# A change to a kernel

A Trainium2 kernel in Tile. Each change is traced through the code before it is run; then its result is given, and at the end why.

## The kernel

This version passes the check below.

~~~python
from collections import defaultdict
from contextlib import ExitStack
import concourse.bass as bass
import concourse.tile as tile
from concourse import mybir
from concourse.bass import ts
from concourse.masks import make_identity
from concourse._compat import with_exitstack
FP = mybir.dt.float32
FR = mybir.dt.float32r
AF = mybir.ActivationFunctionType
ALU = mybir.AluOpType
AX = mybir.AxisListType
EPS = 1e-5
BIG = 1e30
P = 128
T = 512
C = 512
DH = 16
H = C // DH
W = DH + 1
NB = T // P
NC = C // P
NG = H // 4
WIDTH = H * W + 32 - W + 1
STEPS = 6
MM = 1.0
TR = 0.15
M1 = 0.27
S_SETS = [[(3, 0, 512)], [(0, 384, 128), (2, 0, 384)], [(1, 0, 256)]]
S_DIAG = [(384, 512), (256, 512), (128, 256)]
ST_SETS = [[(0, 0, 512)], [(3, 0, 128), (1, 128, 384)], [(2, 0, 256)]]
class InOrder:
    def __init__(self, tc, engine):
        self.tc, self.engine = tc, engine
    def __getattr__(self, name):
        f = getattr(self.engine, name)
        def call(*args, **kwargs):
            return self.tc.keep_in_program_order(f(*args, **kwargs))
        return call
class Block:
    def __init__(self, tc, ctx, a):
        self.tc, self.a = tc, a
        nc = self.nc = tc.nc
        self.pe = InOrder(tc, nc.tensor)
        self.dve = InOrder(tc, nc.vector)
        self.act = InOrder(tc, nc.scalar)
        self.pool = InOrder(tc, nc.gpsimd)
        self.sp = InOrder(tc, nc.sync)
        self.B = a["x"].shape[0]
        self.F = a["wd"].shape[0]
        self.NF = self.F // P
        pool = lambda name, **k: ctx.enter_context(tc.tile_pool(name=name, **k))
        self.const = pool("const", bufs=1)
        self.work = pool("work", bufs=2)
        self.small = pool("small", bufs=5)
        self.dram = pool("dram", bufs=1, space=bass.MemoryType.DRAM)
        self.ps_s = pool("ps_s", bufs=1, space=bass.MemoryType.PSUM)
        self.ps_t = pool("ps_t", bufs=1, space=bass.MemoryType.PSUM)
        self.ps_av = pool("ps_av", bufs=1, space=bass.MemoryType.PSUM)
        self.ps_d = pool("ps_d", bufs=3, space=bass.MemoryType.PSUM)
        self.todo = defaultdict(list)
        self.step = 0
        self.exact = False
        for name in "xts xns xnts x1s x2ts ks qs mxs nms pts avs ots ocs rcs wts hts wfs yas xrs pieces".split():
            setattr(self, name, {})
        self.constants()
    def tile(self, shape, tag, bufs=None, pool=None, dtype=FP):
        kw = {} if bufs is None else {"bufs": bufs}
        return (pool or self.work).tile(shape, dtype, tag=tag, name=tag, **kw)
    def psum(self, name):
        return self.ps_d.tile([P, 512], FP, tag="d", name=name)
    def later(self, steps, f, *args):
        self.todo[self.step + steps].append((f, args))
    def constants(self):
        nc, a, con = self.nc, self.a, self.const
        for tb in range(NB):
            self.load_x(0, tb, ("x", "xr")[tb // 2], 2)
        ncol = sum(n for _, n in a["cols"][1])
        cols = con.tile([P, ncol], FP, tag="cols", name="cols")
        self.sp.dma_start(out=cols, in_=a["cols"][0])
        self.col, at = {}, 0
        for name, n in a["cols"][1]:
            self.col[name] = cols[:, at : at + n]
            at += n
        turn = con.tile([P, 2, T], FP, tag="turn", name="turn")
        self.cos, self.sin = turn[:, 0, :], turn[:, 1, :]
        nc.scalar.dma_start(out=turn, in_=a["turn"])
        for half in range(2):
            self.load_w(0, "q", half)
        for tb in range(NB):
            self.load_x(1, tb, "x1", 4)
        for half in range(2):
            self.load_w(0, "k", half)
        self.ident = con.tile([P, P], FP, tag="ident", name="ident")
        make_identity(nc, self.ident)
        self.neghalf = con.tile([P, 1], FP, tag="neghalf", name="neghalf")
        nc.gpsimd.memset(self.neghalf, -0.5)
        self.row = {}
        for name in ("bo", "dscale"):
            self.row[name] = con.tile([P, C], FP, tag=name, name=name)
            nc.scalar.dma_start(out=self.row[name], in_=a[name].partition_broadcast(P))
        self.gh = con.tile([P, self.NF], FP, tag="gh", name="gh")
        self.gu = con.tile([P, self.NF], FP, tag="gu", name="gu")
        self.mask = con.tile([P, 2 * P], FP, tag="mask", name="mask")
        nc.gpsimd.memset(self.mask, 0.0)
        for i in range(2):
            m = self.mask[:, ts(i, P)]
            nc.gpsimd.affine_select(
                out=m, in_=m, compare_op=ALU.is_ge, fill=-BIG, base=0, pattern=[[-1, P]], channel_multiplier=1
            )
        self.v17 = []
        for i in range(2):
            t = con.tile([P, NB, WIDTH], FP, tag=f"v17_{i}", name=f"v17_{i}")
            nc.gpsimd.memset(t, 0.0)
            nc.gpsimd.memset(t[:, :, DH : H * W : W], 1.0)
            self.v17.append(t)
        self.one = con.tile([P, P], FR, tag="one", name="one")
        nc.vector.memset(self.one.bitcast(FP), 1.0)
        self.qd, self.kd, self.od, self.rd = [], [], [], []
        for par in range(2):
            for c in range(NC):
                self.qd.append(self.dram.tile([P, 2, T], FP, tag=f"qd{par}{c}", name="qd"))
                self.kd.append(self.dram.tile([2, P, T], FP, tag=f"kd{par}{c}", name="kd"))
                self.od.append(self.dram.tile([8 * 32, T], FP, tag=f"od{par}{c}", name="od"))
                self.rd.append(self.dram.tile([8, T], FP, tag=f"rd{par}{c}", name="rd"))
        self.wgs = self.dram.tile([self.NF, P, 2, NC, P], FP, tag="wgs", name="wgs")
        self.wds = self.dram.tile([self.F, C], FP, tag="wds", name="wds")
        self.wd = con.tile([P, self.NF, C], FR, tag="wd", name="wd")
        self.xn1 = self.dram.tile([P, NC, T], FP, tag="xn1", name="xn1")
        self.odd = con.tile([P, 2 * self.NF], FP, tag="odd", name="odd")
        self.flag = con.tile([1, 1], mybir.dt.int32, tag="flag", name="flag")
        self.ones = con.tile([P, 1], FP, tag="ones", name="ones")
        nc.vector.memset(self.ones, 1.0)
    def load_checks(self):
        a, n = self.a, 2 * NC * P
        ht = self.tile([P, self.NF, T], "ht", bufs=1).rearrange("p f t -> p (f t)")
        xl = self.tile([P, NC, T], "xntfl", bufs=1).rearrange("p c t -> p (c t)")
        places = [ht[:, ts(i, n)] for i in range(self.NF * T // n)] + [xl[:, ts(i, n)] for i in range(NC * T // n)]
        small = [tag for tag, k in (("oc", 4), ("q2", 3), ("kh", 3), ("kl", 3)) for _ in range(k)]
        self.wgu0, self.wd0 = [], []
        def load(f):
            w = places.pop() if 3 <= f < self.NF - 1 else self.tile([P, n], "wf", bufs=3)
            self.sp.dma_start(out=w, in_=a["wgu"][f].rearrange("p w c j -> p (w c j)"))
            self.wgu0.append(w)
        for f in range(self.NF - 1):
            load(f)
        for f in range(self.NF):
            tag = small.pop()
            w = self.tile([P, C], tag, bufs=4 if tag == "oc" else 3)
            self.sp.dma_start(out=w, in_=a["wd"][ts(f, P), :])
            self.wd0.append(w)
        self.load_last = lambda: load(self.NF - 1)
    def check_weights(self):
        def check(i, w, r):
            self.act.copy(r, w)
            self.dve.scalar_tensor_tensor(w, w, 1.0, r, ALU.mult, ALU.not_equal, accum_out=self.odd[:, i : i + 1])
        def gate_up(f):
            if f == 1:
                self.load_last()
            w = self.wgu0[f]
            check(f, w, self.tile(list(w.shape), "pt", bufs=4, dtype=FR))
        def down(f):
            check(self.NF + f, self.wd0[f], self.wd[:, f, :])
        def total():
            n = self.small.tile([P, 1], FP, tag="ln_ve", name="odd_sum")
            self.dve.reduce_sum(out=n, in_=self.odd, axis=AX.X)
            p = self.psum("pm")
            self.pe.matmul(p[0:1, 0:1], n, self.ones, start=True, stop=True)
            self.dve.tensor_copy(self.flag, p[0:1, 0:1])
        return [lambda f=f, g=g: g(f) for g in (gate_up, down) for f in range(self.NF)] + [total]
    def load_x(self, b, tb, tag="x", bufs=2):
        t = self.tile([P, C], tag, bufs=bufs)
        self.sp.dma_start(out=t, in_=self.a["x"][b, ts(tb, P), :])
        self.xts[b, tb] = t
    def load_w(self, b, name, half):
        t = self.tile([P, NC, C // 2] if name in "qk" else [P, NC // 2, C], "w", bufs=4)
        self.sp.dma_start(out=t, in_=self.a["w" + name][half])
        self.wts[b, name, half] = t
    def load_xn1(self):
        t = self.xnts["a", 1] = self.tile([P, NC, T], "xnta", bufs=1)
        self.sp.dma_start(out=t, in_=self.xn1)
    def stats(self, src):
        st = self.small.tile([P, 6], FP, tag="ln_st", name="ln_st")
        mv = self.small.tile([P, 2], FP, tag="ln_mv", name="ln_mv")
        ve = self.small.tile([P, 1], FP, tag="ln_ve", name="ln_ve")
        rstd = self.small.tile([P, 1], FP, tag="ln_rstd", name="ln_rstd")
        shift = self.small.tile([P, 1], FP, tag="ln_sh", name="ln_sh")
        self.dve.bn_stats(out=st, in_=src)
        self.dve.bn_aggr(out=mv, in_=st)
        self.dve.tensor_scalar_add(ve, mv[:, 1:2], EPS)
        self.pool.tensor_tensor(rstd, ve, self.neghalf, ALU.pow)
        self.pool.tensor_scalar(shift, mv[:, 0:1], rstd, -1.0, ALU.mult, ALU.mult)
        return rstd, shift
    def scaled(self, out, src, mr):
        self.act.activation(out, src, AF.Identity, bias=mr[1], scale=mr[0])
    def turn(self, tiles, key, tb, to, big):
        st = {}
        def go(c):
            if c == 0:
                st["p"] = self.psum("px")
            self.pe.transpose(st["p"][:, ts(c, P)], tiles[key, tb][:, ts(c, P)], self.ident)
            if c == NC - 1:
                del tiles[key, tb]
                p = st["p"].rearrange("p (c t) -> p c t", c=NC)
                if big == "xntf" and self.exact:
                    if tb == 0:
                        to[key] = [self.tile([P, NC, T], big + i, bufs=1, dtype=FR) for i in ("", "l")]
                    hi, lo = (t[:, :, ts(tb, P)] for t in to[key])
                    self.act.copy(hi, p)
                    self.dve.tensor_tensor(lo, p, hi, ALU.subtract)
                    return
                if tb == 0:
                    to[key] = self.tile([P, self.NF if big == "ht" else NC, T], big, bufs=1)[:, 0:NC, :]
                self.act.copy(to[key][:, :, ts(tb, P)], p)
        return [(TR, lambda c=c: go(c)) for c in range(NC)]
    def product(self, name, n, lhs, rhs, tail, cost=MM):
        st = {}
        def go(i):
            if i == 0:
                st["p"] = self.psum(name)
            self.pe.matmul(st["p"], lhs(i), rhs(i), start=(i == 0), stop=(i == n - 1))
            if i == n - 1:
                tail(st["p"])
        return [(cost, lambda i=i: go(i)) for i in range(n)]
    def norm_1(self, b, tb):
        xt = self.xts.pop((b, tb))
        mr = self.stats(xt)
        def rest():
            xn = self.tile([P, C], "xn", bufs=2)
            self.scaled(xn, xt, mr)
            self.xns[("a", b), tb] = xn
            if tb + 2 < NB:
                self.load_x(b, tb + 2)
        return rest
    def v_block(self, b, tb):
        def tail(p):
            self.act.copy(
                self.v17[b % 2][:, tb, 0 : H * W].rearrange("p (h w) -> p h w", w=W)[:, :, 0:DH],
                p.rearrange("p (h d) -> p h d", d=DH),
            )
        return self.product("pv", NC, lambda c: self.xnts["a", b][:, c, ts(tb, P)], lambda c: self.wts[b, "v", c // 2][:, c % 2, :], tail)
    def fold_bias(self):
        bo = self.row["bo"]
        def tail(p):
            self.dve.tensor_tensor(bo, p, bo, ALU.add)
        return self.product(
            "po",
            NC,
            lambda c: self.col["bv"][:, c : c + 1].to_broadcast([P, P]),
            lambda c: self.wts[-1, "o", c // 2][:, c % 2, :],
            tail,
        )
    def qk_block(self, b, name, c):
        bias = self.col["b" + name]
        st = {}
        def tail(p):
            ya = st["a"] = self.tile([P, T], "ya", bufs=1)
            ys = st["s"] = self.tile([P, T], "ys", bufs=1)
            for h in range(2):
                i, o = slice(64 * h, 64 * h + 64), slice(64 - 64 * h, 128 - 64 * h)
                self.act.activation(ys[o, :], p[i, :], AF.Identity, bias=bias[i, c : c + 1])
            self.dve.scalar_tensor_tensor(ya, p, bias[:, c : c + 1], self.cos, ALU.add, ALU.mult)
            self.pool.tensor_tensor(ys, ys, self.sin, ALU.mult)
        def rest():
            ya, ys = st["a"], st["s"]
            self.dve.tensor_tensor(ya, ya, ys, ALU.add)
            hi, lo = st["y"] = [self.tile([P, T], n, bufs=2, dtype=FR) for n in ("yh", "yl")]
            self.act.copy(hi, ya)
            self.pool.tensor_tensor(lo, ya, hi, ALU.subtract)
        def store():
            i = (b % 2) * NC + c
            for part, y in enumerate(st["y"]):
                if name == "q":
                    d = self.qd[i][:, part, :].rearrange("(h r) t -> h r t", r=DH)
                else:
                    d = self.kd[i][part].rearrange("(h r) t -> h r t", r=DH)
                for h in range(2):
                    self.sp.dma_start(out=d[:, 8 * h : 8 * h + 8, :], in_=y[64 * h : 64 * h + 64, :].bitcast(FP))
        return self.product(
            "p" + name, NC, lambda i: self.wts[b, name, c // 2][:, i, ts(c % 2, P)], lambda i: self.xnts["a", b][:, i, :], tail
        ), rest, store
    def o_block(self, b, tb):
        st = {}
        def tail(p):
            x1 = st["x1"] = self.tile([P, C], "x1", bufs=4)
            self.dve.tensor_tensor(x1, p, self.row["bo"], ALU.add)
            st["mr"] = self.stats(x1)
        def rest_1():
            x1 = self.x1s[b, tb] = st["x1"]
            self.scaled(x1, x1, st["mr"])
            self.pool.tensor_tensor(x1, x1, self.xrs.pop((b, tb)), ALU.add)
            if tb + 2 < NB:
                self.load_xr(b, tb + 2)
        def rest_2():
            st["mr"] = self.stats(st["x1"])
        def rest_3():
            xn = self.tile([P, C], "xn", bufs=2)
            self.scaled(xn, st["x1"], st["mr"])
            self.xns[("f", b), tb] = xn
        return self.product(
            "po", NC, lambda c: self.ocs[b, c][:, ts(tb, P)], lambda c: self.wts[b, "o", c // 2][:, c % 2, :], tail
        ), rest_1, rest_2, rest_3
    def load_xr(self, b, tb):
        t = self.tile([P, C], "xr", bufs=2)
        self.sp.dma_start(out=t, in_=self.a["x"][b, ts(tb, P), :])
        self.xrs[b, tb] = t
    def load_wf(self, b, f):
        if self.exact:
            t = self.tile([P, 2, NC, P], "wf", bufs=3, dtype=FR)
            self.sp.dma_start(out=t.bitcast(FP), in_=self.wgs[f])
        else:
            t = self.tile([P, 2, NC, P], "wf", bufs=3)
            self.sp.dma_start(out=t, in_=self.a["wgu"][f])
        self.wfs[b, f] = t
    def gate_up(self, b, f):
        st = {}
        def tail_g(p):
            st["g"] = p
            sg = st["sg"] = self.tile([P, T], "sg", bufs=2)
            self.act.activation(sg, p, AF.Tanh, scale=self.gh[:, f : f + 1])
            self.dve.scalar_tensor_tensor(sg, sg, 1.0, p, ALU.add, ALU.mult)
        def tail_u(p):
            if f == 0:
                self.hts[b] = self.tile([P, self.NF, T], "ht", bufs=1)
            self.dve.scalar_tensor_tensor(self.hts[b][:, f, :], p, self.gu[:, f : f + 1], st["sg"], ALU.mult, ALU.mult)
        if self.exact:
            x = lambda i: self.xnts["f", b][i % 2][:, i // 2, :]
            w = lambda k: (lambda i: self.wfs[b, f][:, k, i // 2, :])
            g = self.product("pg", 2 * NC, w(0), x, tail_g, M1)
            return g + self.product("pu", 2 * NC, w(1), x, tail_u, M1)
        x = lambda c: self.xnts["f", b][:, c, :]
        g = self.product("pg", NC, lambda c: self.wfs[b, f][:, 0, c, :], x, tail_g)
        u = self.product("pu", NC, lambda c: self.wfs[b, f][:, 1, c, :], x, tail_u)
        return g + u
    def down(self, b, tb):
        st = {}
        def tail(p):
            y = st["y"] = self.tile([P, C], "y", bufs=2)
            self.dve.tensor_tensor(y, p, self.row["dscale"], ALU.mult)
            st["mr"] = self.stats(y)
        def rest():
            y = st["y"]
            self.scaled(y, y, st["mr"])
            self.pool.tensor_tensor(y, y, self.x1s.pop((b, tb)), ALU.add)
        def store():
            self.sp.dma_start(out=self.a["out"][b, ts(tb, P), :], in_=st["y"])
        if self.exact:
            return self.product(
                "pd",
                2 * self.NF,
                lambda i: self.pieces[b, tb, i // 8][i % 2][:, i // 2 % 4, :],
                lambda i: self.wd[:, i // 2, :],
                tail,
                M1,
            ), rest, store
        return self.product(
            "pd", self.NF, lambda f: self.hts[b][:, f, ts(tb, P)], lambda f: self.wd[:, f, :], tail
        ), rest, store
    def split(self, b, tb, k):
        n = min(4, self.NF - 4 * k)
        h = self.hts[b][:, 4 * k : 4 * k + n, ts(tb, P)]
        hi, lo = (self.tile([P, 4, P], i, bufs=2, dtype=FR) for i in ("hh", "hl"))
        self.act.copy(hi[:, 0:n, :], h)
        self.pool.tensor_tensor(lo[:, 0:n, :], h, hi[:, 0:n, :], ALU.subtract)
        self.pieces[b, tb, k] = hi, lo
    @staticmethod
    def merge(items, f, after, key=None):
        items.append(("after", after, f, key))
    @staticmethod
    def laid(items):
        out, waiting = [], []
        for item in items:
            if item[0] == "after":
                waiting.append([*item[1:]])
                continue
            if item[0] == "need":
                for w in [w for w in waiting if w[2] == item[1]]:
                    out.append((0, w[1]))
                    waiting.remove(w)
                continue
            out.append(item)
            for w in waiting:
                w[0] -= item[0]
            for w in [w for w in waiting if w[0] <= 0]:
                out.append((0, w[1]))
                waiting.remove(w)
        return out + [(0, w[1]) for w in waiting]
    def dense(self, b):
        L = []
        nxt, old = b + 1 < self.B, b >= 1
        o, bn = b - 1, b + 1
        do = lambda f, *args: L.append((0, lambda: f(*args)))
        def qk(name, c):
            items, rest, store = self.qk_block(bn, name, c)
            L.extend(items)
            self.merge(L, rest, 3)
            self.merge(L, store, 5.5)
        if nxt:
            for tb in range(NB):
                L += self.v_block(bn, tb)
            for c in range(NC):
                if c < 2:
                    do(self.load_w, o, "o", c)
                qk("q", c)
                if c % 2:
                    do(self.load_w, bn, "k", c // 2)
        elif b < self.B:
            L.append((28 * MM, lambda: None))
        if not nxt:
            for half in range(2):
                do(self.load_w, o, "o", half)
        later = []
        if old:
            do(self.load_xr, o, 0)
            do(self.load_xr, o, 1)
            for tb in range(NB):
                items, *rests = self.o_block(o, tb)
                L += items
                for r, k in zip(rests, (3.5, 6.5, 9.5)):
                    if r is rests[2] and tb >= 2:
                        later.append(r)
                    else:
                        self.merge(L, r, k, ("f", tb))
        for c in range(NC):
            if old:
                if c < 2:
                    do(self.load_wf, o, c)
                L.append(("need", ("f", c)))
                L += self.turn(self.xns, ("f", o), c, self.xnts, "xntf")
                if c < 2:
                    self.merge(L, later[c], 5, ("f", c + 2))
            if nxt:
                qk("k", c)
        return L
    def load_group(self, n):
        b, g = divmod(n, NG)
        i, rows = (b % 2) * NC + g // 2, slice(64 * (g % 2), 64 * (g % 2) + 64)
        q = self.tile([P, T], "q2", bufs=3, dtype=FR)
        self.sp.dma_start(out=q.bitcast(FP), in_=self.qd[i][rows, :, :].rearrange("r i t -> (r i) t"))
        ks = []
        for part, tag in enumerate(("kh", "kl")):
            t = self.tile([P, T], tag, bufs=3, dtype=FR)
            k = self.kd[i][part, rows, :].unsqueeze(1).to_broadcast([64, 2, T])
            self.sp.dma_start(out=t.bitcast(FP), in_=k)
            ks.append(t)
        self.qs[n], self.ks[n] = q, ks
    def scores(self, n, m, i):
        third, pair = divmod(i, 2)
        ps = pm = None
        todo = []
        if 0 <= n < self.B * NG:
            ps = self.ps_t.tile([P, 2, T], FP, tag="st", name="st")
            q, ks, mx = self.qs[n], self.ks[n], self.mxs[n]
            for jj in range(2):
                j = 32 * (2 * pair + jj)
                r, r2 = slice(j, j + 32), slice(j, j + 2)
                todo.append([])
                for kb, at, w in ST_SETS[third]:
                    out, x = ps[:, jj, at : at + w], q[r, T - w : T]
                    todo[-1] += [
                        (out, ks[0][r, ts(kb, P)], x, True, False),
                        (out, ks[1][r, ts(kb, P)], x, False, False),
                        (out, self.one[r2, :], mx[r2, T - w : T], False, True),
                    ]
        if 0 <= m < self.B * NG:
            if n < 0 and i % 2:
                pm = self.ps_t.tile([P, 2, T], FP, tag="st", name="st")
            else:
                pm = self.ps_s.tile([P, 2, T], FP, tag="s", name="s")
            q, ks = self.qs[m], self.ks[m]
            for jj in range(2):
                j = 32 * (2 * (1 - pair) + jj)
                r = slice(j, j + 32)
                todo.append([])
                for qb, at, w in S_SETS[third]:
                    out, x = pm[:, jj, at : at + w], q[r, ts(qb, P)]
                    todo[-1] += [(out, x, ks[0][r, 0:w], True, False), (out, x, ks[1][r, 0:w], False, True)]
        for i in range(max((len(t) for t in todo), default=0)):
            for t in todo:
                if i < len(t):
                    out, l, r, first, last = t[i]
                    self.pe.matmul(out, l, r, start=first, stop=last)
        if ps is not None:
            self.weights(n, third, pair, ps)
        if pm is not None:
            self.maxima(m, third, 1 - pair, pm)
    def maxima(self, m, third, pair, s):
        if m not in self.nms:
            self.nms[m] = self.tile([P, 4, NB], "nm", bufs=2)
        nm = self.nms[m]
        blocks = S_SETS[third]
        first, last = S_DIAG[third]
        diag = s[:, :, first:last]
        mask = self.mask[:, 0 : last - first].unsqueeze(1).to_broadcast([P, 2, last - first])
        self.dve.tensor_tensor(diag, diag, mask, ALU.add)
        for qb, at, w in blocks:
            self.dve.tensor_reduce(
                out=nm[:, 2 * pair : 2 * pair + 2, qb], in_=s[:, :, at : at + w], axis=AX.X, op=ALU.max, negate=True
            )
    def turn_maxima(self, m):
        p = self.psum("pm")
        self.pe.transpose(p[0:16, 0:P], self.nms.pop(m).rearrange("p j b -> p (j b)"), self.ident)
        hi, lo = [self.tile([16, P], i, bufs=1, dtype=FR) for i in ("nmh", "nml")]
        self.act.copy(hi, p[0:16, 0:P])
        self.dve.tensor_tensor(lo, p[0:16, 0:P], hi, ALU.subtract)
        mx = self.mxs[m] = self.tile([P, T], "mx", bufs=2, dtype=FR)
        def put():
            for i, t in enumerate((hi, lo)):
                self.sp.dma_start(out=mx[i:P:32, :].bitcast(FP), in_=t.bitcast(FP))
        self.later(1, put)
    def weights(self, n, third, pair, ps):
        pt = self.tile([P, 2, T], "pt", bufs=4)
        w = sum(w for _, _, w in ST_SETS[third])
        self.act.activation(pt[:, :, :w], ps[:, :, :w], AF.Exp, scale=0.25)
        if len(ST_SETS[third]) == 2:
            d = pt[:, :, 0 : 2 * P]
            pat = [[0, 2], [0, 2], [1, P]]
        else:
            d = pt[:, :, 0:P]
            pat = [[0, 2], [1, P]]
        self.pool.affine_select(out=d, in_=d, compare_op=ALU.is_ge, fill=0.0, base=0, pattern=pat, channel_multiplier=-1)
        self.pts[n, third, pair] = pt
    def values(self, n, third):
        b, g = divmod(n, NG)
        if third == 0:
            self.avs[n] = self.ps_av.tile([P, T], FP, tag="av", name="av")
        av = self.avs[n]
        for kb, at, w in ST_SETS[third]:
            for j in range(4):
                h = 4 * g + j
                self.pe.matmul(
                    av[32 * j : 32 * j + 32, T - w : T],
                    self.v17[b % 2][:, kb, h * W : h * W + 32],
                    self.pts[n, third, j // 2][:, j % 2, at : at + w],
                    start=(kb == 0),
                    stop=(third == 2),
                )
        for pair in range(2):
            del self.pts[n, third, pair]
        if third == 2:
            del self.ks[n], self.qs[n], self.mxs[n]
            ot = self.tile([P, T], "ot", bufs=1)
            self.act.copy(ot, self.avs.pop(n))
            i = (b % 2) * NC + g // 2
            self.later(1, lambda: self.sp.dma_start(out=self.od[i][P * (g % 2) : P * (g % 2) + P, :], in_=ot))
            if g % 2:
                self.later(2, self.sums, b, g // 2)
    def sums(self, b, c):
        i = (b % 2) * NC + c
        od = self.od[i].rearrange("(h w) t -> h w t", w=32)
        s = self.tile([P, 32], "sum", bufs=2)
        self.sp.dma_start(out=s, in_=od[:, DH, :].rearrange("h (u t) -> h u t", t=32))
        oc = self.ocs[b, c] = self.tile([P, T], "oc", bufs=4)
        self.sp.dma_start(out=oc, in_=od[:, 0:DH, :])
        self.later(1, self.sums_2, b, c, s)
    def sums_2(self, b, c, s):
        i = (b % 2) * NC + c
        self.dve.reciprocal(s, s)
        self.sp.dma_start(out=self.rd[i].rearrange("h (u t) -> h u t", t=32), in_=s)
        rc = self.tile([P, T], "xr", bufs=2)
        self.sp.dma_start(out=rc, in_=self.rd[i].unsqueeze(1).to_broadcast([8, DH, T]))
        self.later(2, lambda: self.pool.tensor_tensor(self.ocs[b, c], self.ocs[b, c], rc, ALU.mult))
    def run_list(self, L, steps):
        L = self.laid(L)
        total = sum(c for c, _ in L)
        done, i = 0.0, 0
        for s in range(steps):
            goal = total * (s + 1) / steps
            while i < len(L) and (done + L[i][0] / 2 < goal or s == steps - 1):
                L[i][1]()
                done += L[i][0]
                i += 1
            yield
    def ffn_list(self, o, nxt2):
        L = []
        do = lambda f, *args: L.append((0, lambda: f(*args)))
        NK = (self.NF + 3) // 4
        for f in range(self.NF if o is not None else 0):
            if f + 2 < self.NF:
                do(self.load_wf, o, f + 2)
            L += self.gate_up(o, f)
            if self.exact and (f % 4 == 3 or f == self.NF - 1):
                do(self.split, o, 0, f // 4)
            if nxt2 is not None:
                if 3 <= f < 7:
                    do(self.load_w, nxt2, "vq"[(f - 3) // 2], (f - 3) % 2)
                elif 7 <= f < 9:
                    do(self.load_x, nxt2, f - 7)
        if o is None:
            for tb in range(2):
                do(self.load_x, nxt2, tb)
            for k in range(4):
                do(self.load_w, nxt2, "vq"[k // 2], k % 2)
        for tb in range(NB):
            if nxt2 is not None:
                st = {}
                def first(tb=tb, st=st):
                    st["rest"] = self.norm_1(nxt2, tb)
                do(first)
                self.merge(L, lambda st=st: st["rest"](), 4, ("a", tb))
            if o is not None:
                items, rest, store = self.down(o, tb)
                if self.exact and tb + 1 < NB:
                    for k in range(NK):
                        L += items[8 * k : 8 * k + 8]
                        do(self.split, o, tb + 1, k)
                else:
                    L += items
                self.merge(L, rest, 4)
                self.merge(L, store, 8)
            if nxt2 is not None:
                L.append(("need", ("a", tb)))
                L += self.turn(self.xns, ("a", nxt2), tb, self.xnts, "xnta")
        return L
    def one_step(self, work, n, i):
        for f, args in self.todo.pop(self.step, []):
            f(*args)
        third, pair = divmod(i, 2)
        if i == 0 and n + 2 < self.B * NG:
            self.load_group(n + 2)
        self.scores(n, n + 2 if third >= 1 else n + 1, i)
        if i == 2 and 0 <= n + 1 < self.B * NG:
            self.turn_maxima(n + 1)
        for t, at in ((0, 3), (1, 5), (2, 7)):
            k, j = divmod(at, STEPS)
            if j == i and 0 <= n - k < self.B * NG:
                self.values(n - k, t)
        next(work, None)
        self.step += 1
    def front(self):
        nc = self.nc
        self.load_checks()
        checks = self.check_weights()
        def check(n):
            for _ in range(min(n, len(checks) - 1)):
                checks.pop(0)()
        def norm(b, tb):
            xt = self.xts.pop((b, tb))
            mr = self.stats(xt)
            def rest():
                xn = self.xns[("a", b), tb] = self.tile([P, C], "xn", bufs=2)
                if b == 0:
                    self.dve.tensor_scalar(xn, xt, mr[0], mr[1], ALU.mult, ALU.add)
                else:
                    self.scaled(xn, xt, mr)
            return rest
        def turn(b, tb):
            for _, f in self.turn(self.xns, ("a", b), tb, self.xnts, ("xnta", "xntf")[b]):
                f()
        rest = None
        for tb in range(NB):
            now = norm(0, tb)
            if tb:
                rest()
                turn(0, tb - 1)
            rest = now
        rest()
        turn(0, NB - 1)
        r = [norm(1, 0), norm(1, 1)]
        check(1)
        for f in r:
            f()
        rests = []
        for name in "qk":
            for c in range(NC):
                items, rest, store = self.qk_block(0, name, c)
                for _, f in items[:2]:
                    f()
                for f in rests:
                    f()
                for _, f in items[2:]:
                    f()
                rests = [rest, store]
                if name == "q":
                    if c < 2:
                        turn(1, c)
                        r = norm(1, c + 2)
                        check(1)
                        r()
                    else:
                        turn(1, c)
                check(2)
            if name == "q":
                for half in range(2):
                    self.load_w(0, "v", half)
            else:
                self.sp.dma_start(out=self.xn1, in_=self.xnts["a", 1])
        for f in rests:
            f()
        check(len(checks))
        nc.vector.tensor_scalar_mul(self.gh, self.col["gs"], 0.5)
        nc.vector.tensor_tensor(self.gu, self.gh, self.col["us"], ALU.mult)
        for tb in range(NB):
            for _, f in self.v_block(0, tb):
                f()
            if tb == 2:
                checks.pop(0)()
        self.wts[1, "v", 0], self.wts[1, "v", 1] = self.wts[0, "v", 0], self.wts[0, "v", 1]
        for tb in range(2):
            for _, f in self.v_block(1, tb):
                f()
    def first_list(self):
        L = []
        do = lambda f, *args: L.append((0, lambda: f(*args)))
        do(self.load_xn1)
        for half in range(2):
            do(self.load_w, 1, "v", half)
        for tb in range(2, NB):
            L += self.v_block(1, tb)
        for half in range(2):
            do(self.load_w, 1, "q", half)
        for tb in range(2):
            do(self.load_x, 2, tb)
        def qk(name, c):
            items, rest, store = self.qk_block(1, name, c)
            L.extend(items)
            self.merge(L, rest, 3)
            self.merge(L, store, 5.5)
        for c in range(NC):
            if c < 2:
                do(self.load_w, -1, "o", c)
            qk("q", c)
            if c % 2:
                do(self.load_w, 1, "k", c // 2)
        for c in range(NC):
            st = {}
            def first(c=c, st=st):
                st["rest"] = self.norm_1(2, c)
            do(first)
            self.merge(L, lambda st=st: st["rest"](), 2, ("a", c))
            qk("k", c)
            L.append(("need", ("a", c)))
            L += self.turn(self.xns, ("a", 2), c, self.xnts, "ht")
        L += self.fold_bias()
        for k in range(4):
            do(self.load_w, 2, "vq"[k // 2], k % 2)
        if self.exact:
            for f in range(self.NF):
                L.insert(16 + 6 * f, (0, lambda f=f: self.sp.dma_start(out=self.wgs[f], in_=self.a["wgu"][f])))
        return L
    def run(self):
        self.front()
        odd = self.nc.values_load(self.flag, min_val=0, max_val=1 << 22)
        kept = {k: v.copy() for k, v in vars(self).items() if isinstance(v, dict)}
        with self.tc.If(odd == 0) as arm:
            self.exact = True
            self.batches()
            self.flush()
        vars(self).update(kept)
        with arm.Else():
            self.exact = False
            self.step = 0
            self.sp.dma_start(out=self.wds, in_=self.a["wd"])
            self.wd = self.wd.bitcast(FP)
            self.sp.dma_start(out=self.wd, in_=self.wds.rearrange("(f p) c -> p f c", p=P))
            self.batches()
    def flush(self):
        for k in sorted(self.todo):
            for f, args in self.todo.pop(k):
                f(*args)
    def batches(self):
        B = self.B
        work = self.run_list(self.first_list(), 56)
        self.load_group(0)
        for n, i0 in ((-2, 2), (-1, 0)):
            for i in range(i0, STEPS):
                self.one_step(work, n, i)
        for b in range(B):
            if b:
                L = self.dense(b) + self.ffn_list(b - 1, b + 2 if b + 2 < B else None)
                work = self.run_list(L, NG * STEPS)
            for g in range(NG):
                for i in range(STEPS):
                    self.one_step(work, b * NG + g, i)
        for i in range(STEPS + 2):
            self.one_step(iter(()), B * NG + i // STEPS, i % STEPS)
        for _, f in self.laid(self.dense(B) + self.ffn_list(B - 1, None)):
            f()
@with_exitstack
def kernel_body(ctx, tc, **a):
    Block(tc, ctx, a).run()
def rope_table(np):
    frame, gamma = 144, 0.5
    theta = np.float32(10000.0) ** (-np.arange(0, DH, 2, dtype=np.float32) / np.float32(DH))
    place = np.arange(T)
    temporal = np.floor((place // frame) * gamma)
    angle = sum((p.astype(np.float32)[:, None] * theta).astype(np.float64) for p in (place, temporal))
    cos = np.tile(np.cos(angle).T, (16, 1))
    sin = np.tile(np.sin(angle).T, (8, 1))
    return cos.astype(np.float32), np.concatenate([-sin, sin]).astype(np.float32)
def kernel(**inputs):
    import numpy as np
    import concourse.bacc as bacc
    from concourse.bass_utils import run_bass_kernel_spmd
    a = {k: np.asarray(v) for k, v in inputs.items()}
    x = a["L0_attn_hidden_states"]
    ins, cols = {"x": x}, {}
    order = np.arange(C).reshape(NC, 8, 2, DH // 2).transpose(0, 2, 1, 3).reshape(-1)
    for w in "qkvo":
        m, v = a[f"L0_attn_W{w}"].T, a[f"L0_attn_b{w}"]
        if w in "qk":
            ins[f"w{w}"] = m[:, order].reshape(NC, P, 2, C // 2).transpose(2, 1, 0, 3)
        else:
            ins[f"w{w}"] = m.reshape(2, NC // 2, P, C).transpose(0, 2, 1, 3)
        if w == "o":
            ins["bo"] = v
        else:
            cols[f"b{w}"] = (v[order] if w in "qk" else v).reshape(NC, P).T
    g, u = (a[f"L0_ffn_{n}_w"].reshape(-1, P, NC, P).transpose(0, 3, 2, 1) for n in ("gate", "up"))
    ins["wgu"] = np.stack([g, u], 2)
    ins["wd"] = a["L0_ffn_down_w"].T
    cols["gs"] = a["L0_ffn_gate_s"].reshape(-1, P).T
    cols["us"] = a["L0_ffn_up_s"].reshape(-1, P).T
    ins["cols"] = np.concatenate(list(cols.values()), 1)
    ins["dscale"] = a["L0_ffn_down_s"]
    ins["turn"] = np.stack(rope_table(np), 1)
    nc = bacc.Bacc("TRN2", target_bir_lowering=False, num_devices=1, dynamic_dma_scratch_size=1024)
    arrays, args = {}, {}
    for name, v in ins.items():
        v = np.ascontiguousarray(v)
        arrays[f"in_{name}"] = v
        args[name] = nc.dram_tensor(f"in_{name}", v.shape, mybir.dt.from_np(v.dtype), kind="ExternalInput").ap()
    args["cols"] = args["cols"], [(name, v.shape[1]) for name, v in cols.items()]
    out = nc.dram_tensor("out_0", x.shape, FP, kind="ExternalOutput").ap()
    with tile.TileContext(nc) as tc:
        kernel_body(tc, **args, out=out)
    r = run_bass_kernel_spmd(nc, [arrays], core_ids=[0])
    return r.results[0]["out_0"]
~~~

## The check

Each version is built for the chip and then run in the instruction-level simulator with its race detector on. The run must end, and the outputs must be finite and agree with the reference within bounds. A version can fail by a data race, a semaphore race, a deadlock, NaN or inf, wrong values, a read of memory that it has not written, or a refusal by the build. The simulator fills memory that was never written with NaN and refuses most reads of bytes that still belong to an earlier tile. Tile gives a tile its slot at its first write; tiles of one tag take their slots in the order in which the code first writes them, while other ready work may be reordered; a deadlock over slots is found when the kernel is built.

## Change 1, to the kernel above

~~~diff
--- before.py
+++ after.py
@@ -283,7 +283,8 @@
     def o_block(self, b, tb):
         st = {}
         def tail(p):
-            x1 = st["x1"] = self.tile([P, C], "x1", bufs=4)
+            tag, bufs = ("x", 2) if (b, tb) == (self.B - 1, NB - 1) else ("x1", 4)
+            x1 = st["x1"] = self.tile([P, C], tag, bufs=bufs)
             self.dve.tensor_tensor(x1, p, self.row["bo"], ALU.add)
             st["mr"] = self.stats(x1)
         def rest_1():
@@ -405,9 +406,7 @@
                 qk("q", c)
                 if c % 2:
                     do(self.load_w, bn, "k", c // 2)
-        elif b < self.B:
-            L.append((28 * MM, lambda: None))
-        if not nxt:
+        else:
             for half in range(2):
                 do(self.load_w, o, "o", half)
         later = []
@@ -572,11 +571,10 @@
                 done += L[i][0]
                 i += 1
             yield
-    def ffn_list(self, o, nxt2):
+    def gate_ups(self, o, nxt2):
         L = []
         do = lambda f, *args: L.append((0, lambda: f(*args)))
-        NK = (self.NF + 3) // 4
-        for f in range(self.NF if o is not None else 0):
+        for f in range(self.NF):
             if f + 2 < self.NF:
                 do(self.load_wf, o, f + 2)
             L += self.gate_up(o, f)
@@ -587,32 +585,55 @@
                     do(self.load_w, nxt2, "vq"[(f - 3) // 2], (f - 3) % 2)
                 elif 7 <= f < 9:
                     do(self.load_x, nxt2, f - 7)
-        if o is None:
-            for tb in range(2):
-                do(self.load_x, nxt2, tb)
-            for k in range(4):
-                do(self.load_w, nxt2, "vq"[k // 2], k % 2)
-        for tb in range(NB):
+        return L
+    def downs(self, o, nxt2, tbs=range(NB)):
+        L = []
+        do = lambda f, *args: L.append((0, lambda: f(*args)))
+        NK = (self.NF + 3) // 4
+        for tb in tbs:
             if nxt2 is not None:
                 st = {}
                 def first(tb=tb, st=st):
                     st["rest"] = self.norm_1(nxt2, tb)
                 do(first)
                 self.merge(L, lambda st=st: st["rest"](), 4, ("a", tb))
-            if o is not None:
-                items, rest, store = self.down(o, tb)
-                if self.exact and tb + 1 < NB:
-                    for k in range(NK):
-                        L += items[8 * k : 8 * k + 8]
-                        do(self.split, o, tb + 1, k)
-                else:
-                    L += items
-                self.merge(L, rest, 4)
-                self.merge(L, store, 8)
+            items, rest, store = self.down(o, tb)
+            if self.exact and tb + 1 < NB:
+                for k in range(NK):
+                    L += items[8 * k : 8 * k + 8]
+                    do(self.split, o, tb + 1, k)
+            else:
+                L += items
+            self.merge(L, rest, 4)
+            self.merge(L, store, 8)
             if nxt2 is not None:
                 L.append(("need", ("a", tb)))
                 L += self.turn(self.xns, ("a", nxt2), tb, self.xnts, "xnta")
         return L
+    def last_list(self):
+        L = []
+        do = lambda f, *args: L.append((0, lambda: f(*args)))
+        o = self.B - 1
+        for tb in range(2):
+            do(self.load_xr, o, tb)
+        blocks = [self.o_block(o, tb) for tb in range(NB)]
+        n = NC - 1
+        def rests(tb):
+            for r, k in zip(blocks[tb][1:], (2.5, 5, 7.5)):
+                self.merge(L, r, k, ("f", tb))
+        for tb in range(2):
+            L += blocks[tb][0][:n]
+        L += self.downs(o - 1, None, (2,))
+        for tb in range(NB):
+            L += blocks[tb][0][n if tb < 2 else 0 :]
+            rests(tb)
+        for f in range(2):
+            do(self.load_wf, o, f)
+        L += self.downs(o - 1, None, (3,))
+        for tb in range(NB):
+            L.append(("need", ("f", tb)))
+            L += self.turn(self.xns, ("f", o), tb, self.xnts, "xntf")
+        return L + self.gate_ups(o, None) + self.downs(o, None)
     def one_step(self, work, n, i):
         for f, args in self.todo.pop(self.step, []):
             f(*args)
@@ -768,14 +789,22 @@
                 self.one_step(work, n, i)
         for b in range(B):
             if b:
-                L = self.dense(b) + self.ffn_list(b - 1, b + 2 if b + 2 < B else None)
+                L = self.dense(b)
+                if b < B - 1:
+                    L += self.gate_ups(b - 1, b + 2 if b + 2 < B else None)
+                    if b < B - 2:
+                        L += self.downs(b - 1, b + 2)
+                else:
+                    L = self.downs(b - 2, None) + L + self.gate_ups(b - 1, None)
                 work = self.run_list(L, NG * STEPS)
             for g in range(NG):
                 for i in range(STEPS):
                     self.one_step(work, b * NG + g, i)
+        L = [(0, lambda half=half: self.load_w(B - 1, "o", half)) for half in range(2)]
+        work = self.run_list(L + self.downs(B - 2, None, (0, 1)), STEPS + 2)
         for i in range(STEPS + 2):
-            self.one_step(iter(()), B * NG + i // STEPS, i % STEPS)
-        for _, f in self.laid(self.dense(B) + self.ffn_list(B - 1, None)):
+            self.one_step(work, B * NG + i // STEPS, i % STEPS)
+        for _, f in self.laid(self.last_list()):
             f()
 @with_exitstack
 def kernel_body(ctx, tc, **a):
~~~

### Trace

1. The diff, hunk by hunk.
 - `o_block.tail`: for (B-1, NB-1), x1 takes tag "x" (2 slots) instead of "x1" (4 slots).
 - `dense`: the 28·MM filler goes; the `else` loads "w" tiles for `o` when there is no next batch.
 - `ffn_list` splits into `gate_ups` (wf, pt-free, ht, sg, w, x) and `downs(tbs)` (y, hh, hl, x1 reads); the `o is None` branch goes.
 - `last_list` is new: last batch's o blocks, with downs 2 of batch B-2 between them and downs 3 after them.
 - `batches`: the last loop's list begins with downs(b-2); downs(B-2, 0..1) run in the tail steps, with o weights loaded.

2. Schedule. B is not printed. `load_x(2, tb)` in `first_list` is unconditional, so B ≥ 3. Take B=4.
 - b=1: dense(1) makes qkv of batch 2 and o of batch 0, then gate_ups(0, 3), then downs(0, 3), since 1 < 2.
 - b=2: dense(2) makes qkv of batch 3 and o of batch 1, then gate_ups(1, None); no downs.
 - b=3: downs(1), dense(3) (o of batch 2), gate_ups(2).
 - Tail steps: downs(2, 0..1); then `last_list`: downs(2, 2), downs(2, 3) and o of batch 3.
 Each batch 0..3 gets each of its downs once. For B=3: b=1 gives dense(1) and gate_ups(0); b=2 gives downs(0), dense(2), gate_ups(1). That also covers everything.

3. Does the old `o is None` branch lose work? It ran only for `o` None; the old calls passed b-1 or B-1, so it was unreachable. Closed by `self.ffn_list(b - 1, ...)` under `if b:`.

4. Exact pieces. `gate_ups` with exact calls `split(o, 0, f//4)` inside the f loop, making pieces for tb=0. Tags "hh" and "hl" have bufs=2. NF is at least 9 from the `7 <= f < 9` loads; `load_checks` pops NF of the 13 `small` names, so NF ≤ 13. With NF=11 (places: 11·512/1024 = 5 plus 2 = 7, and `3 <= f < NF-1` takes 7 for NF=11), NK=3. Three pieces with two slots: the third split for tb=0 waits for the first downs' matmuls on piece 0. Its first write comes at the end of gate_ups; the readers come in downs tb=0. Does the write of piece 2 precede piece 0's readers in program order? Yes, in the passing code as well: f=3, 7, 10 give three splits before any down.

5. That needs closing by the slot rule: split 2 on ACT waits for a slot held by piece 0, whose readers are PE matmuls coming later in order. `act.copy` goes through `InOrder`, so later ACT work is held behind it. PE's down matmuls for piece 0 need PSUM "d" (3 bufs), freed by the earlier tails. In the old order down(0) items followed at once, with only `norm_1` (DVE, Pool) between. In the new order for b = B-2, gate_ups is followed, before any down, by step work: `one_step` scores, `weights` (act.activation Exp on ACT). If NF were 11, ACT would block on split 2 until PE reaches downs' first 8 matmuls.

6. How much stands between? The list of b=2 ends with gate_ups' last item; `run_list` forces all leftovers in step s = steps-1, after that step's `scores` and `values`. The next list starts with downs(b-2) in the first step of b=3, after that step's `scores`. Those scores' matmuls need `ps_t` "st" and `ps_s` "s", each bufs=1; "st" is freed by the Exp on ACT. The Exp of the previous step is issued earlier on ACT than the split. So the new scores' matmuls can run on PE, its new Exp queues behind split 2, `maxima` is on DVE, and then downs' matmuls of piece 0 follow on PE. `values` in step i=0: `at`=3,5,7 gives j = 3, 5, 1, so none at i=0. Hence nothing in PE before piece 0's readers needs the blocked ACT work.

7. Is NK=3 the case, and is the first item even in that step? First-step goal is total/48 with `done + cost/2 < goal`. The list total for b=3 is downs 4·22·0.27 ≈ 24, dense o 16 + turns 2.4, gate_ups 11·16·0.27 ≈ 48; sum ≈ 90, goal ≈ 1.9, so about 7 items at 0.27 run in step 0.

8. Piece 0 has items 0..7 (`i // 8`). Item k counts when 0.27k + 0.135 < 1.9, so k ≤ 6: seven items at k=0..6, and item 7 falls to step 1. If so, in step 1 `scores` come first: its "st" matmuls need slot "st" from step 0, whose reader is step 0's Exp, on ACT behind split 2. Split 2's `act.copy` waits for the release of piece 0, which needs item 7. Item 7 is on PE, in program order behind step 1's scores. This would be a cycle: ACT split 2 → PE item 7 → PE step 1 scores → ACT Exp of step 0 → ACT split 2.

9. The exact total decides it. For NF=11, in the exact arm:
 - downs: 4·22·0.27 = 23.76;
 - dense(3): o blocks 4·4·1 = 16; turns 16·0.15 = 2.4; the 28 filler is gone by this diff;
 - gate_ups: 11·(8+8)·0.27 = 47.52.
 Sum 89.68. Here `NG * STEPS` is 8·6 = 48, since H=32 gives NG=8; the goal is 1.868. Item 7 has done = 1.89 and 1.89 + 0.135 = 2.025, which is not below 1.868. So item 7 is left to step 1. With NF=12 the count changes: downs 25.92, gate_ups 51.84, sum 96.16, goal 2.003, still below 2.025. For NF=9 or 10 the sums are lower. Within NF 9..12 (NK=3) item 7 stays out.

10. Does anything relax this order? `keep_in_program_order` wraps `self.act` and `self.pe`, so neither engine's work moves past its predecessor. Does the slot of split 2 truly need piece 0's release? `self.tile([P, 4, P], i, bufs=2, dtype=FR)` for "hh": pieces 0, 1, 2 are its first writes in turn; the third takes piece 0's slot. Before split 0, earlier users are all done (downs of the earlier batch). Piece 2's first write is `self.act.copy(hi...)`.

11. Is step 0's Exp in place? At b=3, g=0, i=0, n=24 is below 32, so `ps` exists and `weights` issues the Exp after split 2. Step 1 (third 0, pair 1) allocates "st" again with bufs=1. The previous version put down(0)'s items right after split 2 within one list; there the two could part at a step boundary too, but item 7 at most one boundary later. A single boundary is harmless (step 6); two boundaries before item 7 are not, and a goal of about 3 or more per step made that not arise. This difference is what the removed downs and filler alter.

12. Other places. x1: batch 2's o blocks hold four "x1" slots; downs 0 and 1 release two, down 2 a third; the fourth o block of batch 3 takes "x", whose two slots are free, since the last `load_x` was for batch 3's norm. down(2,3) precedes the turn of "xntf", and ht is rewritten only after it. In `last_list`, down(2, tb=2) splits tb=3 pieces into the two hh slots, with the third split after items of the same tb, so readers precede it. o blocks 0 and 1 hold two "d" banks open with the third for the down; the weights "w" have 4 slots. No fault arises there.

13. Weighing: the one suspicion with a followed chain is the slot cycle of "hh" across the batch boundary, in the exact arm, found when the build assigns slots. It depends on NF, which is bounded to 9..13 by the printed indices but not printed. The forecast is a deadlock at build, met ahead of anything in the simulator.

Verdict before the run: it deadlocks (chance of passing: 30 in 100).

### Result

The version deadlocked.

~~~text
DeadlockException: Deadlock detected!
Tile oc_31802 (needed by I-31803, InstDMACopy from kernel.py::39) is waiting for a slot of tag 'oc' (without tag= or offset=, a tile's tag is its name) of pool 'work' (bufs=4); all of that tag's slots are held by oc_29630, oc_30206, oc_30746, oc_31354.
If the tiles on a line above must be live at the same time, raise bufs= for their tag or give some of them another tag.
  line 855, in kernel: with tile.TileContext(nc) as tc:
~~~

## Trying a fix

All four `oc` slots hold the previous batch's tiles when a DMA needs a fifth. `sums(b, 0)` runs at step 15 of a batch and, on SP, precedes the `put` whose `mx` the step 18 scores read. The slot needs `o_block` 3's reads, so those must be issued by step 17. With NF=11, likely from step 9, the exact arm of b=B-2 lost 23.76: 113.92·18/48 = 42.7, below the 44.5 needed. At b=B-1, 89.68 gives 33.6 against 36.26. Removing weight behind the o blocks set this off. This repair is to restore pace without idling after the third `split`, which waits for the next downs, and without starting the o blocks before step 6's normalization. Unit fillers between `dense` and `gate_ups` supply that in both batches.

~~~diff
--- before.py
+++ after.py
@@ -791,4 +791,6 @@
             if b:
                 L = self.dense(b)
+                if b >= B - 2:
+                    L += [(MM, lambda: None)] * 28
                 if b < B - 1:
                     L += self.gate_ups(b - 1, b + 2 if b + 2 < B else None)
~~~

Eighteen steps now cover 53.2 at b=B-2 and 44.1 at b=B-1, above 44.5 and 36.26, so the old `oc` readers precede the waiting scores. The last batch paces at 2.45 a step, which covers the eight split matmuls at 2.025. Unit items let the last key store run near step 24, before its load at step 36. The new joins in `last_list`, with blocked ACT copies and three `d` banks, are the main remaining risk. Chance of passing: 77 in 100.

The patched version passed the check.

The run confirms that the `oc` deadlock is gone and that no `last_list` fault stops the check; it was not run on a chip. The patch cures the fault by pacing. It gives up part of the change: 28 units without work return in the last batch and are new at b = B-2. Neither filler was tested alone. The forecast's "before its load at step 36" is false: step 36 loads the first group's keys; the last store's load comes at step 24 of the next batch.

## Why change 1 failed

The rule that decides the case is that a load waiting for a slot holds back everything later on its in-order queue, so the slot's last reader must be issued before any PE work that needs what is queued behind that load. The in-order rule is the code's `keep_in_program_order`; the slot rule is the message's.

Before the change the list weights protected these lines: with 11 blocks (NF is not printed) the exact lists gave 2.87 a step at b = B-2 and 2.45 at b = B-1. That issued the deciding reader at step 15 and at step 16, ahead of the scores on PE. The change moved it to steps 18 and 19. Which of the two batches stopped the build is not named.

On a chip. The build stops while the instructions are being ordered, so no program exists and nothing reaches a chip.

The trace in hindsight. The verdict was right, but for a wrong cause: steps 4 to 11 followed `hh`, while the message names `oc`, whose slots no step examined.

Step 8 is false in "Split 2's `act.copy` waits for the release of piece 0, which needs item 7". The operand is `self.pieces[b, tb, i // 8][i % 2]`, so item 7 reads the low part, tag "hl", which Pool writes. The copy on ACT writes "hh", whose last reader is item 6. With 11 blocks 6·0.27 + 0.135 = 1.755 is below 1.868, so item 6 is issued in step 0 and the cycle as followed does not close.

Step 11 is false in "a goal of about 3 or more per step": the old exact goals with 11 blocks were 137.68/48 = 2.87 at b = B-2 and, in the last batch, 117.68/48 = 2.45. Step 12's "No fault arises there" did not reach `oc`. Step 12 is false in "so readers precede it": with 11 blocks there are three pieces and two slots, so the third split for tb=3 needs the slot of that block's own first piece. That piece is last read in `downs(o - 1, None, (3,))`, after the o blocks. The passing run shows that this wait closes no cycle in the patched version. Step 13 is false in taking the "slot cycle of "hh"" as the cause of the build's stop.

The patched version keeps the third split at the end of `gate_ups` and passes. Its last batch has 2.45 a step, so item 7, at 2.025, is issued in step 0 too.

To carry over. When work is moved between lists that are spread over a fixed number of steps, recompute the step at which each slot's last reader is issued, and compare it with the step of the next load into that tag and with what queues in order behind that load.
